# A change to a kernel

A Trainium2 kernel in raw Bass. Each change is traced through the code before it is run; then its result is given, and at the end why.

## The inputs

The reference program's inputs, by name, type and shape:

~~~text
x: float32 [6250, 256]
src: int32 [200000]
dst: int32 [200000]
L0_gnn_W: float32 [256, 256]
L0_gnn_a_l: float32 [1, 4, 64]
L0_gnn_a_r: float32 [1, 4, 64]
L0_mix_Wqkv: float32 [1536, 256]
L0_mix_Wout: float32 [256, 512]
L0_mix_bout: float32 [256]
L0_ffn_gate_w: float32 [256, 8]
L0_ffn_gate_b: float32 [8]
L0_ffn_w1: float32 [8, 256, 1024]
L0_ffn_b1: float32 [8, 1024]
L0_ffn_w2: float32 [8, 1024, 256]
L0_ffn_b2: float32 [8, 256]
~~~

## The kernel

This version passes the check below. Parts that the changes do not touch are left out, as marked.

~~~python
from contextlib import ExitStack
import concourse.bass as bass
from concourse import mybir
F32 = mybir.dt.float32
I32 = mybir.dt.int32
BF16 = mybir.dt.bfloat16
ALU = mybir.AluOpType
ACT = mybir.ActivationFunctionType
AX = mybir.AxisListType.X
RMAX = bass.bass_isa.ReduceOp.max
ds = bass.ds
P = 128
NODES, D, EDGES = 6250, 256, 200000
HEADS, HD = 4, 64
MH, INNER = 8, 512
EXPERTS, FF = 8, 1024
CAP = -(-5 * NODES // (4 * EXPERTS))
ALPHA, EPS = 0.2, 1e-5
NT = -(-NODES // P)
CT = 7
CH = NT // CT
LAST = NODES - (NT - 1) * P
KC = D // P
ROW = D + HEADS
# ... lines 25 to 28 left out
COLS = 1 << LB
SHORT = EDGES // P
REST = EDGES - SHORT * P
GT, HT = 8, 4
GROUPS = -(-EDGES // (GT * P))
ET = GROUPS * GT
RING = 4
# ... lines 36 to 38 left out
AHEAD = STEPS + HOTS - NT - GROUPS
# ... lines 40 to 45 left out
PRIME = 16
def setup_consts(nc, m):
    ctx = ExitStack()
    with ctx:
        made = ctx.enter_context(nc.semaphore("c_made"))
        block = ctx.enter_context(nc.Block())
        @block.gpsimd
        def _(pool):
            nc.gpsimd.memset(m.ident[:, :], 0.0).then_inc(made, 1)
            nc.gpsimd.memset(m.ones[:, :], 1.0)
            nc.gpsimd.memset(m.tri[:, :], 1.0).then_inc(made, 1)
            nc.gpsimd.memset(m.zeros[:, :], 0.0)
            nc.gpsimd.iota(m.lane[:, :], [[0, 1]], base=0, channel_multiplier=1)
            nc.gpsimd.iota(m.iota[:, :], [[1, P]], base=0, channel_multiplier=0,
                           allow_small_or_imprecise_dtypes=True)
            nc.gpsimd.iota(m.iota_row[:, :], [[1, STEPS + HOTS]], base=0, channel_multiplier=0,
                           allow_small_or_imprecise_dtypes=True)
            pool.wait_ge(made, 2)
            nc.gpsimd.affine_select(out=m.ident[:, :], in_=m.ident[:, :], compare_op=ALU.not_equal, fill=1.0,
                                    base=0, pattern=[[-1, P]], channel_multiplier=1)
            nc.gpsimd.affine_select(out=m.tri[:, :], in_=m.tri[:, :], compare_op=ALU.is_ge, fill=0.0,
                                    base=0, pattern=[[1, P]], channel_multiplier=-1)
def node_rows(nc, m, x, W, a_l, a_r, slots):
    ctx = ExitStack()
    with ctx:
        sem = lambda n: ctx.enter_context(nc.semaphore(n))
        sb = lambda n, s, d=F32: ctx.enter_context(nc.sbuf_tensor(n, s, d))
        x_in = [sem(f"n_x{g}") for g in range(CH)]
        w_in, a_in = sem("n_w"), sem("n_a")
        link_v, var_ok, std_ok = sem("n_link"), sem("n_var"), sem("n_std")
        xn_ok, xt_ok, xs_ok, saved = sem("n_xn"), sem("n_xt"), sem("n_xs"), sem("n_saved")
        h_ok, h_copied, cleared = sem("n_h"), sem("n_hc"), sem("n_clr")
# ... lines 78 to 100 left out
        block = ctx.enter_context(nc.Block())
        @block.sync
        def _(sp):
# ... lines 104 to 124 left out
        def _(dve):
            n = [0]
            def link(ins):
# ... lines 128 to 134 left out
            LINKS = 7
# ... lines 136 to 196 left out
        def _(act):
            with act.Fori(0, CH) as g:
                act.wait_ge(var_ok, g + 1)
                nc.scalar.activation(std[:, :], rstd[:, :], ACT.Sqrt).then_inc(std_ok, 1)
                for k in range(CT):
                    act.wait_ge(xt_ok, g * CT + k + 1)
                    act.wait_ge(h_ok, g * CT)
                    act.wait_ge(saved, g)
                    nc.scalar.activation(xs[:, k, :], psx[k % 2][:, 0:D], ACT.Copy).then_inc(xs_ok, 1)
                    if k >= 1:
                        act.wait_ge(h_ok, g * CT + k)
                        nc.scalar.activation(hc[:, k - 1, :], psh[(k - 1) % 2][:, 0:D], ACT.Copy).then_inc(h_copied, 1)
                act.wait_ge(h_ok, g * CT + CT)
                nc.scalar.activation(hc[:, CT - 1, :], psh[(CT - 1) % 2][:, 0:D], ACT.Copy).then_inc(h_copied, 1)
        @block.tensor
        def _(pe):
            pe.wait_ge(w_in, 16)
            with pe.Fori(0, CH) as g:
                for k in range(CT + 1):
                    if k < CT:
                        pe.wait_ge(xn_ok, g * CT + k + 1)
                        pe.wait_ge(xs_ok, g * CT + max(k - 1, 0))
                        for c in range(KC):
                            last = nc.tensor.transpose(psx[k % 2][:, c * P:(c + 1) * P], xn[:, k, c * P:(c + 1) * P],
                                                       m.ident[:, :])
                        last.then_inc(xt_ok, 1)
                    if k >= 1:
                        pe.wait_ge(xs_ok, g * CT + k)
                        pe.wait_ge(h_copied, g * CT + max(k - 2, 0))
                        for c in range(KC):
                            last = nc.tensor.matmul(psh[(k - 1) % 2][:, 0:D], xs[:, k - 1, c * P:(c + 1) * P],
                                                    w_sb[:, c, :], start=c == 0, stop=c == KC - 1)
                        last.then_inc(h_ok, 1)
        @block.gpsimd
        def _(pool):
            with pool.Fori(0, CH) as g:
                pool.wait_ge(row_out, 16 * g)
                pool.sem_inc(m.held, 1)
                nc.gpsimd.memset(row[:, :, 0:D], 0.0).then_inc(cleared, 1)
                pool.wait_ge(xs_ok, (g + 1) * CT)
                nc.gpsimd.tensor_copy(m.xt_all[:, ds(g * CT * D, CT * D)],
                                      xs[:, :, :].rearrange("p t c -> p (t c)")).then_inc(saved, 1)
            pool.wait_ge(hr_max, 1)
            nc.gpsimd.partition_all_reduce(top[:, :], peak[:, :], P, RMAX).then_inc(all_max, 1)
def edge_sort(nc, m, src, dst, Wqkv, Wout, bout):
    ctx = ExitStack()
    with ctx:
        sem = lambda n: ctx.enter_context(nc.semaphore(n))
        sb = lambda n, s, d=F32: ctx.enter_context(nc.sbuf_tensor(n, s, d))
        loaded, stage_done, turned = sem("s_load"), sem("s_stage"), sem("s_turn")
# ... lines 247 to 250 left out
        turn = sb("s_turns", [P, 8])
# ... lines 252 to 255 left out
        below = sb("s_below", [P, NT + 1, 2])
# ... lines 257 to 264 left out
        w_in, w_turned, w_copied, w_ready = sem("k_win"), sem("k_wturn"), sem("k_wcopy"), sem("k_wready")
# ... lines 266 to 276 left out
        scale = sb("k_scalesb", [P, 2 * MH])
        power = sb("k_power", [P, 2 * MH])
        ps_k, ps_v, ps_dots = m.ps[4:6], m.ps[6], m.ps[7]
        m_in, m_made, m_taken, cleared = sem("k_min"), sem("k_mmade"), sem("k_mtaken"), sem("k_clr")
        xs_ok, mixed, based = sem("k_xs"), sem("k_mixed"), sem("k_based")
        PAIRS = INNER // P
# ... lines 283 to 295 left out
        block = ctx.enter_context(nc.Block())
        @block.gpsimd
        def _(pool):
# ... lines 299 to 304 left out
            with pool.Fori(0, KVT // 2) as g:
                for q in range(2):
# ... lines 307 to 310 left out
                    link = n * 3 + (PRIME + 2)
# ... lines 312 to 328 left out
        def _(act):
# ... lines 330 to 336 left out
            with act.Fori(0, KVT // 2) as g:
                for q in range(2):
# ... lines 339 to 343 left out
                    for part, (src_ps, dst_sb, off, read) in enumerate(((ps_v, v_sb[q], 1, v_read),
# ... lines 345 to 347 left out
                        for h in range(MH):
                            at = slice(off * INNER + h * HD, off * INNER + (h + 1) * HD)
# ... lines 350 to 364 left out
            nc.scalar.activation(mixer.rearrange("p k d -> p (k d)"), m.ps[6][:, :], ACT.Copy,
                                 scale=1.0 / NODES).then_inc(m_taken, 1)
# ... lines 367 to 379 left out
        def _(sp):
            sp.dma_start(w_nat[:, :, :], Wqkv[INNER:3 * INNER, :].rearrange("(j p) c -> p j c", p=P)).then_inc(w_in, 16)
            sp.dma_start(b_row[:, :], bout.rearrange("(a n) -> a n", a=1)).then_inc(m_in, 16)
            sp.wait_ge(stage_done, 2)
            for t, d in ((src_sb, src), (dst_sb, dst)):
                sp.dma_start(t[:, 0:SHORT], d[0:SHORT * P].rearrange("(p f) -> p f", p=P)).then_inc(loaded, 16)
                sp.dma_start(t[0:REST, SHORT:SHORT + 1],
                             d[SHORT * P:EDGES].rearrange("(p f) -> p f", f=1)).then_inc(loaded, 16)
            sp.wait_ge(w_turned, 4)
            sp.dma_start(wq, Wqkv[0:INNER, :].rearrange("(j p) c -> p j c", p=P)).then_inc(m_in, 16)
            sp.dma_start(wo, Wout.rearrange("(k p) f -> p k f", p=P)).then_inc(m_in, 16)
        @block.vector
        def _(dve):
# ... lines 393 to 457 left out
            fin = keys[cur[0]]
# ... lines 459 to 468 left out
            rows = ET * P // COLS
# ... lines 470 to 479 left out
            dve.wait_ge(turned, 4 * len(turns) + 1)
# ... lines 481 to 492 left out
            dve.wait_ge(turned, 4 * len(turns) + 2)
# ... lines 494 to 512 left out
        def _(pe):
            pe.sem_inc(kv_ok, PRIME)
            pe.sem_inc(dots_ok, PRIME - 1)
            pe.wait_ge(w_in, 16)
# ... lines 517 to 578 left out
            pe.sem_inc(mixed, PRIME)
            pe.wait_ge(cleared, 1)
# ... lines 581 to 588 left out
            for at, (count, which) in enumerate(turns):
                pe.wait_ge(stage_done, count)
                for q in range(4):
# ... lines 592 to 595 left out
                    last.then_inc(turned, 1)
# ... lines 597 to 600 left out
            nc.tensor.matmul(m.ps[4][:, 0:NT + 1], m.ones[:, :], belows[:, :], start=True,
                             stop=True).then_inc(turned, 1)
            pe.wait_ge(stage_done, marks["rows"])
# ... lines 604 to 606 left out
            last.then_inc(turned, 1)
def attention_steps(nc, m):
    ctx = ExitStack()
    with ctx:
        sem = lambda n: ctx.enter_context(nc.semaphore(n))
        sb = lambda n, s, d=F32: ctx.enter_context(nc.sbuf_tensor(n, s, d))
        tile_base = sb("e_base", [P, NT + 1])
        index_ok = sem("e_index")
        landed = [sem(f"e_land{r}") for r in range(RING)]
        arrived = sem("e_arrived")
        rows = sb("e_rows", [P, RING * GT * ROW])
        index = [sb(f"e_index{r}", [P, GT], I32) for r in range(RING)]
        rel_ok, hot_ok, turned_ok, back_ok, src_ok = (sem(f"e_{n}") for n in ("rel", "hot", "turned", "back", "src"))
        link_s, raw_ok, exp_ok, msg_ok, summed, taken = (sem(f"e_{n}") for n in
# ... lines 621 to 629 left out
        block = ctx.enter_context(nc.Block())
# ... lines 631 to 633 left out
        def _(sp):
            with sp.Fori(0, GROUPS // RING) as n:
                for s in range(RING):
                    sp.wait_ge(landed[s], (n + 1) * (16 * GT))
                    sp.sem_inc(arrived, 1)
            sp.sem_inc(arrived, AHEAD)
        @block.gpsimd
        def _(pool):
            with pool.Fori(0, GROUPS // RING) as n:
                for s in range(RING):
                    need = pool.value_load(m.needed[0:1, ds(n * RING + s, 1)], min_val=0, max_val=STEPS)
                    pool.wait_ge(msg_ok, need * 2 + PRIME)
                    nc.gpsimd.tensor_copy(index[s][:, :],
                                          m.dst_of[:, ds((n * RING + s) * GT, GT)]).then_inc(index_ok, 1)
                    pool.wait_ge(index_ok, n * RING + (s + 1))
                    pool.sem_inc(m.held, 1)
                    for t in range(GT):
                        at = (s * GT + t) * ROW
                        nc.gpsimd.indirect_dma_start(
                            out=rows[:, at:at + ROW], out_offset=None, in_=m.table,
                            in_offset=bass.IndirectOffsetOnAxis(ap=index[s][:, t:t + 1], axis=0),
                        ).then_inc(landed[s], 16)
        @block.vector
        def _(dve):
            for s in (rel_ok, hot_ok, link_s, raw_ok, msg_ok, taken):
                dve.sem_inc(s, PRIME)
            nc.vector.tensor_scalar(tile_base[:, :], m.iota[:, 0:NT + 1], float(P), None, ALU.mult).then_inc(rel_ok, 1)
            dve.wait_ge(rel_ok, PRIME + 1)
# ... lines 662 to 664 left out
            def one_hot(n, b, i, buf):
# ... lines 666 to 670 left out
                nc.vector.tensor_tensor(hot[:, buf, :].rearrange("p (t e) -> p t e", e=P),
                                        m.iota[:, :].unsqueeze(1).to_broadcast([P, GT, P]),
                                        rel[:, :].unsqueeze(2).to_broadcast([P, GT, P]),
                                        ALU.is_equal).then_inc(hot_ok, 1)
            def logits(n, part):
                dve.wait_ge(src_ok, done(n))
                dve.wait_ge(exp_ok, done(n - 1))
                nc.vector.tensor_reduce(vals[:, :, :], by_value, AX, ALU.add).then_inc(link_s, 1)
                dve.wait_ge(link_s, n * 3 + (PRIME + 1))
                nc.vector.tensor_tensor(raw[:, :, :], part[:, :, D:ROW], vals[:, :, 0:HEADS], ALU.add).then_inc(link_s, 1)
                dve.wait_ge(link_s, n * 3 + (PRIME + 2))
                nc.vector.scalar_tensor_tensor(out=raw[:, :, :], in0=raw[:, :, :], scalar=ALPHA, in1=raw[:, :, :],
                                               op0=ALU.mult, op1=ALU.max).then_inc(link_s, 1)
                dve.wait_ge(link_s, n * 3 + (PRIME + 3))
# ... lines 685 to 690 left out
            def messages(n, part, buf):
                dve.wait_ge(exp_ok, done(n))
                for h in range(2):
                    t = slice(h * HT, (h + 1) * HT)
                    nc.vector.tensor_tensor(msg[:, buf, t, 0:D].rearrange("p t (h d) -> p t h d", h=HEADS),
                                            part[:, t, 0:D].rearrange("p t (h d) -> p t h d", h=HEADS),
                                            msg[:, buf, t, D:ROW].unsqueeze(3).to_broadcast([P, HT, HEADS, HD]),
                                            ALU.mult).then_inc(msg_ok, 1)
            def take(n, b, buf):
                dve.wait_ge(summed, done(n))
                dve.wait_ge(taken, done(n - 1))
                nc.vector.tensor_tensor(m.acc[:, ds(b * ROW, ROW)], m.acc[:, ds(b * ROW, ROW)], ps_out[buf][:, 0:ROW],
                                        ALU.add).then_inc(taken, 1)
# ... lines 704 to 725 left out
        def _(act):
            for s in (back_ok, exp_ok):
                act.sem_inc(s, PRIME)
            def back(n):
                act.wait_ge(src_ok, done(n - 1))
                for h in range(2):
                    act.wait_ge(turned_ok, n * 2 + (PRIME + h + 1))
                    nc.scalar.activation(hot_tr[:, h * HT * P:(h + 1) * HT * P], ps_hot[h][:, :],
                                         ACT.Copy).then_inc(back_ok, 1)
            def exponentials(n, buf):
                act.wait_ge(raw_ok, done(n))
                act.wait_ge(summed, done(n - 2))
                nc.scalar.activation(msg[:, buf, :, D:ROW], raw[:, :, :], ACT.Exp).then_inc(exp_ok, 1)
            back(0)
            back(1)
            exponentials(0, 0)
            with act.Fori(0, STEPS // PASS) as g:
                for k in range(PASS):
                    n = g * PASS + k
                    exponentials(n + 1, (k + 1) % 2)
                    back(n + 2)
        @block.tensor
        def _(pe):
            for s in (turned_ok, src_ok, summed):
                pe.sem_inc(s, PRIME - 1 if s is summed else PRIME)
# ... lines 751 to 754 left out
            def turn(n, buf):
                pe.wait_ge(hot_ok, done(n))
                pe.wait_ge(back_ok, done(n - 1, 2))
                for h in range(2):
                    for t in range(HT):
                        at = (h * HT + t) * P
                        ins = nc.tensor.transpose(ps_hot[h][:, t * P:(t + 1) * P], hot[:, buf, at:at + P],
                                                  m.ident[:, :])
                    ins.then_inc(turned_ok, 1)
            def look_up(n, b):
# ... lines 765 to 767 left out
                for t in range(GT):
                    ins = nc.tensor.matmul(ps_src[:, t * w:(t + 1) * w], hot_tr[:, t * P:(t + 1) * P],
                                           m.src_parts[:, ds(b * w, w)], start=True, stop=True)
                ins.then_inc(src_ok, 1)
            def sums(n, hot_buf, buf):
                pe.wait_ge(taken, done(n - 2))
                for h in range(2):
                    pe.wait_ge(msg_ok, n * 2 + (PRIME + h + 1))
                    for t in range(h * HT, (h + 1) * HT):
                        ins = nc.tensor.matmul(ps_out[buf][:, 0:ROW], hot[:, hot_buf, t * P:(t + 1) * P],
                                               msg[:, buf, t, :], start=t == 0, stop=t == GT - 1)
                ins.then_inc(summed, 1)
            turn(0, 0)
            look_up(0, pe.value_load(m.tile_at[0:1, 1:2], min_val=0, max_val=NT))
            turn(1, 1)
            with pe.Fori(0, STEPS // PASS) as g:
                for k in range(PASS):
                    n = g * PASS + k
# ... lines 786 to 797 stand in the diff
        link_v, xn_ok, xt_ok, xts_ok, lg_ok, lg_read, saved = (sem(f"m_{n}") for n in
                                                                ("link", "xn", "xt", "xts", "lg", "lgr", "saved"))
        xs = sb("m_xssb", [P, CT, D])
        xn = sb("m_xnsb", [P, CT, D])
        xts = sb("m_xtsb", [P, CT, D])
        link_d = sem("m_linkd")
        den = sb("m_den", [P, CT, HEADS])
        stats = sb("m_stats", [P, CT, 6])
        mv = sb("m_mv", [P, CT, 2])
        var = sb("m_varsb", [P, CT])
        std = sb("m_stdsb", [P, CT])
        rstd = sb("m_rstd", [P, CT])
        logits = sb("m_logits", [P, NT * EXPERTS])
        lg = logits[:, :].rearrange("p (t e) -> p t e", e=EXPERTS)
        big = lambda n: sb(n, [P, NT, EXPERTS])
        pick, wide, excl, ones_t = big("m_pick"), big("m_wide"), big("m_excl"), sb("m_onest", [P, NT])
        total = big("m_total")
        small = lambda n: sb(n, [P, NT])
        peak, first, prob, pos, kept, here, base, far = (small(f"m_{n}") for n in
                                                         ("peak", "first", "prob", "pos", "kept", "here", "base", "far"))
        order = sb("m_order", [P, EXPERTS])
        real = sb("m_real", [P, 1])
        to_slot = sb("m_toslot", [P, NT], I32)
        gate, exp_ok, count_ok, routed = sem("m_gate"), sem("m_exp"), sem("m_count"), sem("m_routed")
        idx = sb("m_idx", [P, CT], I32)
        idx_ok, src_ok, sent = sem("m_idx"), sem("m_src"), sem("m_sent")
        block = ctx.enter_context(nc.Block())
        @block.sync
# ... lines 826 to 831 stand in the diff
            with pe.Fori(0, CH) as g:
                for t in range(CT + 1):
                    if t < CT:
                        pe.wait_ge(xn_ok, g * CT + t + 1)
                        pe.wait_ge(xts_ok, g * CT + max(t - 1, 0))
                        for k in range(KC):
                            last = nc.tensor.transpose(m.ps[2 + t % 2][:, k * P:(k + 1) * P],
                                                       xn[:, t, k * P:(k + 1) * P], m.ident[:, :])
                        last.then_inc(xt_ok, 1)
                    if t >= 1:
                        q = t - 1
                        pe.wait_ge(xts_ok, g * CT + t)
                        pe.wait_ge(lg_read, g * CT + max(q - 1, 0))
                        for k in range(KC):
                            nc.tensor.matmul(m.ps[4 + q % 2][:, 0:EXPERTS], xts[:, q, k * P:(k + 1) * P], g_w[:, k, :],
                                             start=k == 0, stop=False)
                        nc.tensor.matmul(m.ps[4 + q % 2][:, 0:EXPERTS], m.ones[0:1, :], g_row[0:1, :], start=False,
                                         stop=True).then_inc(lg_ok, 1)
            pe.wait_ge(routed, 1)
            nc.tensor.matmul(m.ps[6][:, 0:NT * EXPERTS], m.tri[:, :], pick[:, :, :].rearrange("p t e -> p (t e)"),
# ... lines 852 to 855 left out
        def _(act):
            with act.Fori(0, CH) as g:
                act.wait_ge(var_ok, g + 1)
                nc.scalar.activation(std[:, :], var[:, :], ACT.Sqrt).then_inc(std_ok, 1)
                for t in range(CT + 1):
                    if t < CT:
                        act.wait_ge(xt_ok, g * CT + t + 1)
                        act.wait_ge(lg_ok, g * CT)
                        nc.scalar.activation(xts[:, t, :], m.ps[2 + t % 2][:, 0:D], ACT.Copy).then_inc(xts_ok, 1)
                    if t >= 1:
                        act.wait_ge(lg_ok, g * CT + t)
                        nc.scalar.activation(logits[:, ds((g * CT + (t - 1)) * EXPERTS, EXPERTS)],
                                             m.ps[4 + (t - 1) % 2][:, 0:EXPERTS], ACT.Copy).then_inc(lg_read, 1)
            act.wait_ge(gate, 5)
            nc.scalar.activation(wide[:, :, :], wide[:, :, :], ACT.Exp).then_inc(exp_ok, 1)
            with act.Fori(0, CH) as g:
                act.wait_ge(sent, g * (16 * CT))
                act.wait_ge(saved, CH)
                nc.scalar.activation(xs[:, :, :].rearrange("p t d -> p (t d)"), m.xt_all[:, ds(g * CT * D, CT * D)],
                                     ACT.Copy).then_inc(src_ok, 1)
        @block.vector
        def _(dve):
            LINKS = 3
            with dve.Fori(0, CH) as g:
                acc = m.acc[:, ds(g * CT * ROW, CT * ROW)].rearrange("p (t c) -> p t c", c=ROW)
                nc.vector.tensor_scalar(den[:, :, :], acc[:, :, D:ROW], 1e-37, None, ALU.max).then_inc(link_d, 1)
# ... lines 882 to 884 left out
                nc.vector.tensor_tensor(acc[:, :, 0:D].rearrange("p t (h d) -> p t h d", h=HEADS),
                                        acc[:, :, 0:D].rearrange("p t (h d) -> p t h d", h=HEADS),
                                        den[:, :, :].unsqueeze(3).to_broadcast([P, CT, HEADS, HD]),
                                        ALU.mult).then_inc(link_d, 1)
                dve.wait_ge(link_d, g * 3 + 3)
                nc.vector.tensor_tensor(acc[:, :, 0:D], acc[:, :, 0:D],
                                        m.xt_all[:, ds(g * CT * D, CT * D)].rearrange("p (t c) -> p t c", c=D),
                                        ALU.add).then_inc(added, 1)
                dve.wait_ge(added, g + 1)
                dve.sem_inc(m.held, 1)
# ... lines 895 to 897 left out
                dve.wait_ge(link_v, g * LINKS + 1)
                dve.sem_inc(m.held, 1)
# ... lines 900 to 902 left out
                dve.wait_ge(link_v, g * LINKS + 2)
                nc.vector.tensor_scalar(var[:, :], mv[:, :, 1], EPS, None, ALU.add).then_inc(var_ok, 1)
                dve.wait_ge(std_ok, g + 1)
                nc.vector.reciprocal(rstd[:, :], std[:, :]).then_inc(link_v, 1)
                dve.wait_ge(link_v, g * LINKS + 3)
                dve.wait_ge(xt_ok, g * CT)
                dve.wait_ge(saved, g)
                for t in range(CT):
                    nc.vector.tensor_scalar(xn[:, t, :], m.acc[:, ds((g * CT + t) * ROW, D)], mv[:, t, 0:1],
                                            rstd[:, t:t + 1], ALU.subtract, ALU.mult).then_inc(xn_ok, 1)
# ... lines 913 to 930 left out
            nc.vector.tensor_scalar(pick[:, NT - 1, :], pick[:, NT - 1, :], real[:, 0:1], None,
                                    ALU.mult).then_inc(routed, 1)
# ... lines 933 to 957 left out
            then(nc.vector.tensor_scalar(pos[:, :], pos[:, :], float(CAP - 1), 0.0, ALU.min, ALU.max))
            then(nc.vector.tensor_tensor(pos[:, :], pos[:, :], base[:, :], ALU.add))
            nc.vector.tensor_copy(m.from_slot[:, :], pos[:, :]).then_inc(routed, 1)
        @block.gpsimd
        def _(pool):
            with pool.Fori(0, CH) as g:
                pool.wait_ge(xn_ok, (g + 1) * CT)
                pool.sem_inc(m.held, 1)
                nc.gpsimd.tensor_copy(m.xt_all[:, ds(g * CT * D, CT * D)],
                                      xn[:, :, :].rearrange("p t d -> p (t d)")).then_inc(saved, 1)
            pool.wait_ge(routed, 2)
            with pool.Fori(0, CH) as g:
                pool.wait_ge(sent, g * (16 * CT))
                pool.sem_inc(m.held, 1)
                nc.gpsimd.tensor_copy(idx[:, :], to_slot[:, ds(g * CT, CT)]).then_inc(idx_ok, 1)
                pool.wait_ge(idx_ok, g + 1)
                pool.wait_ge(src_ok, g + 1)
                pool.sem_inc(m.held, 1)
                for t in range(CT):
                    nc.gpsimd.indirect_dma_start(
                        out=slots, out_offset=bass.IndirectOffsetOnAxis(ap=idx[:, t:t + 1], axis=0),
# ... lines 979 to 984 stand in the diff
        sem = lambda n: ctx.enter_context(nc.semaphore(n))
        sb = lambda n, s, d=F32: ctx.enter_context(nc.sbuf_tensor(n, s, d))
        ST = -(-CAP // P)
        FULL = CAP // P
        TAIL = CAP - FULL * P
        FT = FF // P
        size = lambda j: P if j < FULL else TAIL
        halves = [(0, 512), (512, CAP - 512)]
        b_in, b_turned, b_ok = sem("f_bin"), sem("f_bturn"), sem("f_bok")
        loaded = [sem(f"f_load{q}") for q in range(2)]
        stored = [sem(f"f_store{q}") for q in range(2)]
        turned, turned_ok, mid, mid_ok, y_ok, y_out = (sem(f"f_{n}") for n in
                                                       ("turn", "turnok", "mid", "midok", "y", "yout"))
# ... lines 998 to 1162 stand in the diff
            sp.dma_start(out[(NT - 1) * P:NODES, :], m.x_sum[0:LAST, NT - 1, 0:D]).then_inc(left, 16)
            sp.wait_ge(left, 16 * (CH + 1))
class Memory:
    def __init__(self, nc, ctx):
        def sb(n, s, d=F32):
            return ctx.enter_context(nc.sbuf_tensor(n, s, d))
        self.ident = sb("ident", [P, P])
        self.ones = sb("ones", [P, P])
        self.tri = sb("tri", [P, P])
        self.zeros = sb("zeros", [P, INNER])
        self.lane = sb("lane", [P, 1], I32)
        self.iota = sb("iota", [P, P])
        self.iota_row = sb("iota_row", [1, STEPS + HOTS])
        self.acc = sb("acc", [P, (NT + 1) * ROW])
        self.x_all = self.acc[:, 0:(NT + 1) * D]
        self.x_sum = self.acc[:, 0:NT * ROW].rearrange("p (t c) -> p t c", c=ROW)
        self.hlr = sb("hlr", [P, (NT + 1) * 2 * HEADS])
        self.src_parts = sb("src_parts", [P, (NT + 1) * 2 * HEADS * PARTS], BF16)
        self.group_at = sb("group_at", [1, STEPS + HOTS + 1], I32)
        self.tile_at = sb("tile_at", [1, STEPS + HOTS + 1], I32)
        self.plan = sb("plan", [1, STEPS], I32)
        self.needed = sb("needed", [1, GROUPS], I32)
        self.weight = sb("weight", [P, NT])
        self.from_slot = sb("from_slot", [P, NT], I32)
        self.ps = [ctx.enter_context(nc.psum_tensor(f"ps{i}", [P, 512], F32)) for i in range(8)]
        self.held = ctx.enter_context(nc.semaphore("held"))
def gps_layer(nc, x, src, dst, W, a_l, a_r, Wqkv, Wout, bout, gate_w, gate_b, w1, b1, w2, b2, out):
    table = nc.dram_tensor("node_table", [NT * P, ROW], F32).ap()
    slots = nc.dram_tensor("expert_slots", [EXPERTS * CAP, D], F32).ap()
    results = nc.dram_tensor("expert_results", [EXPERTS * CAP, D], F32).ap()
    ctx = ExitStack()
    with ctx:
        m = Memory(nc, ctx)
        m.table = table
        setup_consts(nc, m)
        with nc.sbuf_tensor("xt_all", [P, (NT + 2) * D], F32) as m.xt_all:
            node_rows(nc, m, x, W, a_l, a_r, slots)
            with nc.sbuf_tensor("src_of", [P, ET + (AHEAD + 1) * GT], F32) as m.src_of, \
# ... lines 1201 to 1208 stand in the diff
def kernel(**inputs):
    import numpy as _np
    import concourse.bacc as _bacc
    from concourse import mybir as _mybir
    from concourse.bass_utils import run_bass_kernel_spmd as _run
    nc = _bacc.Bacc("TRN2", target_bir_lowering=False, num_devices=1)
    arrays, args = {}, []
    for name in _INS:
        a = _np.ascontiguousarray(inputs[name])
        arrays[f"in_{name}"] = a
        args.append(nc.dram_tensor(f"in_{name}", a.shape, _mybir.dt.from_np(a.dtype), kind="ExternalInput").ap())
# ... lines 1220 to 1222 left out
    return r.results[0]["out_x"]
~~~

## The check

Each version is built for the chip and then run in the instruction-level simulator with its race detector on. The run must end, and the outputs must be finite and agree with the reference within bounds. A version can fail by a data race, a semaphore race, a deadlock, NaN or inf, wrong values, a read of memory that it has not written, or a refusal by the build. The simulator fills memory that was never written with NaN and refuses most reads of bytes that still belong to an earlier tile. The race detector takes semaphore waits and drains, with what follows from them, as order. Queue order serves between TensorE's matmuls and transposes, except in the row-tile case below; on another engine it does not order a compute instruction's write after an earlier compute instruction's read, whatever the distance. It also counts as data races, when nothing orders them, two engines on one PSUM bank and 32-partition quadrant, reads included; two matmuls from different row tiles of one tiling mode into one bank and quadrant; and two Pool instructions in which different Q7 cores both read or both write the same 16 partitions, the cores being counted from each operand's start partition. A wait on an engine's compute instruction covers its earlier compute instructions. Most reads of SBUF or PSUM bytes last written under another tensor's name are refused, padding included.

## Change 1, to the kernel above

~~~diff
--- before.py
+++ after.py
@@ -786,12 +786,12 @@
                     look_up(n + 1, tile_of(n + 1))
                     turn(n + 2, (k + 2) % HOTS)
                     sums(n, k, k % 2)
-def sum_and_route(nc, m, gate_w, gate_b, slots):
+def sum_and_route(nc, m, gate_w, gate_b, w1, w2, slots):
     ctx = ExitStack()
     with ctx:
         sem = lambda n: ctx.enter_context(nc.semaphore(n))
         sb = lambda n, s, d=F32: ctx.enter_context(nc.sbuf_tensor(n, s, d))
-        w_in = sem("m_win")
+        w_in, early = sem("m_win"), sem("m_early")
         g_w = sb("m_gw", [P, KC, EXPERTS])
         g_row = sb("m_grow", [1, EXPERTS])
         added, var_ok, std_ok = sem("m_added"), sem("m_var"), sem("m_std")
@@ -826,6 +826,9 @@
         def _(sp):
             sp.dma_start(g_w[:, :, :], gate_w.rearrange("(k p) e -> p k e", p=P)).then_inc(w_in, 16)
             sp.dma_start(g_row[:, :], gate_b.rearrange("(a n) -> a n", a=1)).then_inc(w_in, 16)
+            for q in range(2):
+                load_expert(sp, m, w1, w2, q, q, early)
+            sp.wait_ge(early, 64)
         @block.tensor
         def _(pe):
             pe.wait_ge(w_in, 32)
@@ -979,6 +982,9 @@
                         in_=xs[:, t, :], in_offset=None, bounds_check=EXPERTS * CAP - 1,
                         oob_is_err=False).then_inc(sent, 16)
             pool.wait_ge(sent, 16 * NT)
+def load_expert(sp, m, w1, w2, e, q, loaded):
+    sp.dma_start(m.w1_sb[q][:, :, :], w1[ds(e, 1), :, :].rearrange("e (k p) f -> p (e k) f", p=P)).then_inc(loaded, 16)
+    sp.dma_start(m.w2_sb[q][:, :, :], w2[ds(e, 1), :, :].rearrange("e (f p) d -> p (e f) d", p=P)).then_inc(loaded, 16)
 def experts(nc, m, slots, w1, b1, w2, b2, results):
     ctx = ExitStack()
     with ctx:
@@ -998,165 +1004,186 @@
         b1_nat = sb("f_b1n", [EXPERTS * FT, P])
         b1_t = sb("f_b1t", [P, EXPERTS * FT])
         b2_row = sb("f_b2", [1, EXPERTS * D])
-        w1_sb = [sb(f"f_w1{q}", [P, KC, FF]) for q in range(2)]
-        w2_sb = [sb(f"f_w2{q}", [P, FT, D]) for q in range(2)]
-        rows = [sb(f"f_rows{q}", [P, ST, D]) for q in range(2)]
+        rows, y_sb = ([m.xt_all[:, at * ST * D:(at + 1) * ST * D].rearrange("p (j d) -> p j d", d=D)
+                       for at in places] for places in ((0, 1), (2, 3)))
         rows_t = [sb(f"f_rowst{q}", [P, KC, CAP]) for q in range(2)]
         hidden = sb("f_hidden", [P, FT, CAP])
-        y_sb = [sb(f"f_y{q}", [P, ST, D]) for q in range(2)]
+        PAIRS = EXPERTS // 2
+        MIDS = 2 * FT
         block = ctx.enter_context(nc.Block())
         @block.sync
         def _(sp):
-            sp.dma_start(b1_nat[:, :], b1.rearrange("e (f p) -> (e f) p", p=P)).then_inc(b_in, 16)
-            sp.dma_start(b2_row[:, :], b2.rearrange("e d -> (e d)").rearrange("(a n) -> a n", a=1)).then_inc(b_in, 16)
+            def load_rows(e, q):
+                sp.dma_start(rows[q][:, 0:FULL, :], slots[ds(e * CAP, FULL * P), :].rearrange(
+                    "(j p) d -> p j d", p=P)).then_inc(loaded[q], 16)
+                sp.dma_start(rows[q][0:TAIL, FULL, :], slots[ds(e * CAP + FULL * P, TAIL), :]).then_inc(loaded[q], 16)
             def store(e, q):
-                sp.wait_ge(y_out, (e + 1) * ST)
+                sp.wait_ge(y_out, e * ST + (PRIME + ST))
                 sp.dma_start(results[ds(e * CAP, FULL * P), :].rearrange("(j p) d -> p j d", p=P),
                              y_sb[q][:, 0:FULL, :]).then_inc(stored[q], 16)
                 sp.dma_start(results[ds(e * CAP + FULL * P, TAIL), :],
                              y_sb[q][0:TAIL, FULL, :]).then_inc(stored[q], 16)
-            with sp.Fori(0, EXPERTS // 2) as pair:
+            for q in range(2):
+                sp.sem_inc(stored[q], PRIME)
+                sp.sem_inc(loaded[q], 32)
+                load_rows(q, q)
+            sp.dma_start(b1_nat[:, :], b1.rearrange("e (f p) -> (e f) p", p=P)).then_inc(b_in, 16)
+            sp.dma_start(b2_row[:, :], b2.rearrange("e d -> (e d)").rearrange("(a n) -> a n", a=1)).then_inc(b_in, 16)
+            with sp.Fori(0, PAIRS - 1) as pair:
                 for q in range(2):
                     e = pair * 2 + q
-                    sp.wait_ge(y_ok, pair * (2 * ST))
-                    sp.dma_start(w1_sb[q][:, :, :], w1[ds(e, 1), :, :].rearrange("e (k p) f -> p (e k) f", p=P)
-                                 ).then_inc(loaded[q], 16)
-                    sp.dma_start(w2_sb[q][:, :, :], w2[ds(e, 1), :, :].rearrange("e (f p) d -> p (e f) d", p=P)
-                                 ).then_inc(loaded[q], 16)
-                    sp.dma_start(rows[q][:, 0:FULL, :], slots[ds(e * CAP, FULL * P), :].rearrange(
-                        "(j p) d -> p j d", p=P)).then_inc(loaded[q], 16)
-                    sp.dma_start(rows[q][0:TAIL, FULL, :], slots[ds(e * CAP + FULL * P, TAIL), :]).then_inc(loaded[q], 16)
-                for q in range(2):
-                    store(pair * 2 + q, q)
+                    sp.wait_ge(y_ok, e * ST + (PRIME + ST))
+                    load_rows(e + 2, q)
+                    load_expert(sp, m, w1, w2, e + 2, q, loaded[q])
+                    store(e, q)
             for q in range(2):
-                sp.wait_ge(stored[q], 32 * (EXPERTS // 2))
+                store(EXPERTS - 2 + q, q)
+            for q in range(2):
+                sp.wait_ge(stored[q], PRIME + 32 * PAIRS)
         @block.tensor
         def _(pe):
+            pe.sem_inc(y_ok, PRIME)
+            def turn(e, q, j):
+                pe.wait_ge(turned_ok, e * ST + (PRIME + j - 1))
+                n = size(j)
+                for k in range(KC):
+                    last = nc.tensor.transpose(m.ps[j % 2][:, k * P:k * P + n], rows[q][0:n, j, k * P:(k + 1) * P],
+                                               m.ident[0:n, 0:n])
+                last.then_inc(turned, 1)
+            def expert(pair, q, turn_next):
+                e = pair * 2 + q
+                pe.wait_ge(turned_ok, e * ST + (PRIME + ST))
+                for s, (at, w) in enumerate(halves):
+                    for f in range(FT):
+                        n = s * FT + f
+                        pe.wait_ge(mid_ok, e * MIDS + (PRIME + n - 3))
+                        for k in range(KC):
+                            last = nc.tensor.matmul(m.ps[2 + n % 4][:, 0:w], m.w1_sb[q][:, k, f * P:(f + 1) * P],
+                                                    rows_t[q][:, k, at:at + w], start=k == 0, stop=k == KC - 1)
+                        last.then_inc(mid, 1)
+                if turn_next:
+                    pe.wait_ge(loaded[1 - q], (pair + q) * 64 + 64)
+                for j in range(ST):
+                    n = size(j)
+                    if turn_next:
+                        turn(e + 1, 1 - q, j)
+                    pe.wait_ge(mid_ok, e * MIDS + (PRIME + (FT if (j + 1) * P <= halves[0][1] else MIDS)))
+                    pe.wait_ge(y_out, e * ST + (PRIME + j - 1))
+                    for f in range(FT):
+                        nc.tensor.matmul(m.ps[6 + j % 2][0:n, 0:D], hidden[:, f, j * P:j * P + n],
+                                         m.w2_sb[q][:, f, :], start=f == 0, stop=False)
+                    nc.tensor.matmul(m.ps[6 + j % 2][0:n, 0:D], m.ones[0:1, 0:n], b2_row[0:1, ds(e * D, D)],
+                                     start=False, stop=True).then_inc(y_ok, 1)
             pe.wait_ge(b_in, 32)
-            nc.tensor.transpose(m.ps[0][:, 0:EXPERTS * FT], b1_nat[:, :],
+            nc.tensor.transpose(m.ps[2][:, 0:EXPERTS * FT], b1_nat[:, :],
                                 m.ident[0:EXPERTS * FT, 0:EXPERTS * FT]).then_inc(b_turned, 1)
+            pe.wait_ge(loaded[0], 64)
+            for j in range(ST):
+                turn(0, 0, j)
             pe.wait_ge(b_ok, 1)
-            with pe.Fori(0, EXPERTS // 2) as pair:
-                for q in range(2):
-                    e = pair * 2 + q
-                    pe.wait_ge(loaded[q], (pair + 1) * 64)
-                    for j in range(ST):
-                        pe.wait_ge(turned_ok, e * ST + max(j - 1, 0))
-                        n = size(j)
-                        for k in range(KC):
-                            last = nc.tensor.transpose(m.ps[j % 2][:, k * P:k * P + n],
-                                                       rows[q][0:n, j, k * P:(k + 1) * P], m.ident[0:n, 0:n])
-                        last.then_inc(turned, 1)
-                    pe.wait_ge(turned_ok, (e + 1) * ST)
-                    for f in range(FT):
-                        for s, (at, w) in enumerate(halves):
-                            n = 2 * f + s
-                            pe.wait_ge(mid_ok, e * (2 * FT) + max(n - 3, 0))
-                            for k in range(KC):
-                                last = nc.tensor.matmul(m.ps[2 + n % 4][:, 0:w], w1_sb[q][:, k, f * P:(f + 1) * P],
-                                                        rows_t[q][:, k, at:at + w], start=k == 0, stop=k == KC - 1)
-                            last.then_inc(mid, 1)
-                    pe.wait_ge(mid_ok, (e + 1) * (2 * FT))
-                    for j in range(ST):
-                        n = size(j)
-                        pe.wait_ge(y_out, e * ST + max(j - 1, 0))
-                        for f in range(FT):
-                            nc.tensor.matmul(m.ps[6 + j % 2][0:n, 0:D], hidden[:, f, j * P:j * P + n],
-                                             w2_sb[q][:, f, :], start=f == 0, stop=False)
-                        nc.tensor.matmul(m.ps[6 + j % 2][0:n, 0:D], m.ones[0:1, 0:n], b2_row[0:1, ds(e * D, D)],
-                                         start=False, stop=True).then_inc(y_ok, 1)
+            with pe.Fori(0, PAIRS - 1) as pair:
+                expert(pair, 0, True)
+                expert(pair, 1, True)
+            expert(PAIRS - 1, 0, True)
+            expert(PAIRS - 1, 1, False)
         @block.scalar
         def _(act):
+            act.sem_inc(mid_ok, PRIME)
             act.wait_ge(b_turned, 1)
-            nc.scalar.activation(b1_t[:, :], m.ps[0][:, 0:EXPERTS * FT], ACT.Copy).then_inc(b_ok, 1)
+            nc.scalar.activation(b1_t[:, :], m.ps[2][:, 0:EXPERTS * FT], ACT.Copy).then_inc(b_ok, 1)
             act.wait_ge(b_ok, 1)
-            with act.Fori(0, EXPERTS // 2) as pair:
-                for q in range(2):
-                    e = pair * 2 + q
-                    act.wait_ge(y_ok, e * ST)
+            with act.Fori(0, EXPERTS) as e:
+                act.wait_ge(y_ok, e * ST + PRIME)
+                for s, (at, w) in enumerate(halves):
                     for f in range(FT):
-                        for s, (at, w) in enumerate(halves):
-                            n = 2 * f + s
-                            act.wait_ge(mid, e * (2 * FT) + (n + 1))
-                            act.sem_inc(m.held, 1)
-                            nc.scalar.activation(hidden[:, f, at:at + w], m.ps[2 + n % 4][:, 0:w], ACT.Relu,
-                                                 bias=b1_t[:, ds(e * FT + f, 1)]).then_inc(mid_ok, 1)
+                        n = s * FT + f
+                        act.wait_ge(mid, e * MIDS + (n + 1))
+                        act.sem_inc(m.held, 1)
+                        nc.scalar.activation(hidden[:, f, at:at + w], m.ps[2 + n % 4][:, 0:w], ACT.Relu,
+                                             bias=b1_t[:, ds(e * FT + f, 1)]).then_inc(mid_ok, 1)
         @block.vector
         def _(dve):
-            with dve.Fori(0, EXPERTS // 2) as pair:
-                for q in range(2):
-                    e = pair * 2 + q
-                    for j in range(ST):
-                        n = size(j)
-                        dve.wait_ge(turned, e * ST + (j + 1))
-                        nc.vector.tensor_copy(rows_t[q][:, :, j * P:j * P + n],
-                                              m.ps[j % 2][:, 0:KC * P].rearrange("p (k s) -> p k s", k=KC)[:, :, 0:n]
-                                              ).then_inc(turned_ok, 1)
-                    dve.wait_ge(stored[q], pair * 32)
-                    for j in range(ST):
-                        n = size(j)
-                        dve.wait_ge(y_ok, e * ST + (j + 1))
-                        dve.sem_inc(m.held, 1)
-                        nc.vector.tensor_copy(y_sb[q][0:n, j, :], m.ps[6 + j % 2][0:n, 0:D]).then_inc(y_out, 1)
+            for s in (turned_ok, y_out):
+                dve.sem_inc(s, PRIME)
+            def take_turned(e, q, j):
+                n = size(j)
+                dve.wait_ge(turned, e * ST + (j + 1))
+                nc.vector.tensor_copy(rows_t[q][:, :, j * P:j * P + n],
+                                      m.ps[j % 2][:, 0:KC * P].rearrange("p (k s) -> p k s", k=KC)[:, :, 0:n]
+                                      ).then_inc(turned_ok, 1)
+            def expert(pair, q, turn_next):
+                e = pair * 2 + q
+                dve.wait_ge(stored[q], pair * 32 + PRIME)
+                for j in range(ST):
+                    n = size(j)
+                    if turn_next:
+                        take_turned(e + 1, 1 - q, j)
+                    dve.wait_ge(y_ok, e * ST + (PRIME + j + 1))
+                    nc.vector.tensor_copy(y_sb[q][0:n, j, :], m.ps[6 + j % 2][0:n, 0:D]).then_inc(y_out, 1)
+            for j in range(ST):
+                take_turned(0, 0, j)
+            with dve.Fori(0, PAIRS - 1) as pair:
+                expert(pair, 0, True)
+                expert(pair, 1, True)
+            expert(PAIRS - 1, 0, True)
+            expert(PAIRS - 1, 1, False)
 def combine(nc, m, results, out):
     ctx = ExitStack()
     with ctx:
         sem = lambda n: ctx.enter_context(nc.semaphore(n))
         sb = lambda n, s, d=F32: ctx.enter_context(nc.sbuf_tensor(n, s, d))
         FMAX = 3.4028234e38
-        landed = [sem(f"o_land{t}") for t in range(CT)]
-        free, idx_ok, link_v, cleared, left = sem("o_free"), sem("o_idx"), sem("o_link"), sem("o_clr"), sem("o_left")
-        added = sem("o_added")
-        idx = sb("o_idxsb", [P, CT], I32)
-        y = sb("o_y", [P, CT, D])
-        safe = sb("o_safe", [P, 2, D])
-        inf = sb("o_inf", [P, 2, D])
-        fin = sb("o_fin", [P, D], I32)
+        landed = [[sem(f"o_land{q}{t}") for t in range(CT)] for q in range(2)]
+        idx_ok, weighed, link_v, added, left = (sem(f"o_{n}") for n in ("idx", "weighed", "link", "added", "left"))
+        idx = [sb(f"o_idx{q}", [P, CT], I32) for q in range(2)]
+        y = [sb(f"o_y{q}", [P, CT, D]) for q in range(2)]
+        safe = sb("o_safe", [P, CT, D])
+        below = sb("o_below", [P, CT, D])
+        finite = sb("o_finite", [P, CT, D], I32)
         block = ctx.enter_context(nc.Block())
         @block.gpsimd
         def _(pool):
-            with pool.Fori(0, CH) as g:
-                pool.wait_ge(added, g * CT)
-                pool.sem_inc(m.held, 1)
-                nc.gpsimd.tensor_copy(idx[:, :], m.from_slot[:, ds(g * CT, CT)]).then_inc(idx_ok, 1)
+            for g in range(CH):
+                q = g % 2
+                if g >= 2:
+                    pool.wait_ge(added, g - 1)
+                nc.gpsimd.tensor_copy(idx[q][:, :], m.from_slot[:, g * CT:(g + 1) * CT]).then_inc(idx_ok, 1)
                 pool.wait_ge(idx_ok, g + 1)
-                pool.sem_inc(m.held, 1)
                 for t in range(CT):
                     nc.gpsimd.indirect_dma_start(
-                        out=y[:, t, :], out_offset=None, in_=results,
-                        in_offset=bass.IndirectOffsetOnAxis(ap=idx[:, t:t + 1], axis=0)).then_inc(landed[t], 16)
+                        out=y[q][:, t, :], out_offset=None, in_=results,
+                        in_offset=bass.IndirectOffsetOnAxis(ap=idx[q][:, t:t + 1], axis=0)).then_inc(landed[q][t], 16)
+        @block.scalar
+        def _(act):
+            for g in range(CH):
+                for t in range(CT):
+                    act.wait_ge(landed[g % 2][t], (g // 2 + 1) * 16)
+                    nc.scalar.activation(y[g % 2][:, t, :], y[g % 2][:, t, :], ACT.Copy,
+                                         scale=m.weight[:, g * CT + t:g * CT + t + 1]).then_inc(weighed, 1)
         @block.vector
         def _(dve):
-            LINKS = 5
-            with dve.Fori(0, CH) as g:
-                for t in range(CT):
-                    n = g * CT + t
-                    dve.wait_ge(landed[t], (g + 1) * 16)
-                    dve.wait_ge(added, n)
-                    nc.vector.memset(safe[:, 0, :], 0.0)
-                    nc.vector.tensor_scalar(y[:, t, :], y[:, t, :], m.weight[:, ds(n, 1)], None,
-                                            ALU.mult).then_inc(link_v, 1)
-                    dve.wait_ge(link_v, n * LINKS + 1)
-                    nc.vector.tensor_scalar(fin[:, :], y[:, t, :], 0.0, 0.0, ALU.mult, ALU.is_equal)
-                    nc.vector.tensor_scalar(inf[:, 0, :], y[:, t, :], FMAX, 1e4, ALU.is_gt, ALU.mult)
-                    nc.vector.tensor_scalar(inf[:, 1, :], y[:, t, :], -FMAX, -1e4, ALU.is_lt,
-                                            ALU.mult).then_inc(link_v, 1)
-                    dve.wait_ge(link_v, n * LINKS + 2)
-                    dve.sem_inc(m.held, 1)
-                    nc.vector.copy_predicated(safe[:, 0, :], fin[:, :], y[:, t, :])
-                    nc.vector.tensor_tensor(inf[:, 0, :], inf[:, 0, :], inf[:, 1, :], ALU.add).then_inc(link_v, 1)
-                    dve.wait_ge(link_v, n * LINKS + 3)
-                    nc.vector.tensor_tensor(safe[:, 0, :], safe[:, 0, :], inf[:, 0, :], ALU.add).then_inc(link_v, 1)
-                    dve.wait_ge(link_v, n * LINKS + 4)
-                    nc.vector.tensor_tensor(m.acc[:, ds(n * ROW, D)], m.acc[:, ds(n * ROW, D)], safe[:, 0, :],
-                                            ALU.add).then_inc(added, 1)
-                    nc.vector.engine_nop().then_inc(link_v, 1)
+            LINKS = 3
+            for g in range(CH):
+                q = g % 2
+                dve.wait_ge(weighed, (g + 1) * CT)
+                nc.vector.tensor_scalar(finite[:, :, :], y[q][:, :, :], 0.0, 0.0, ALU.mult, ALU.is_equal)
+                nc.vector.tensor_scalar(safe[:, :, :], y[q][:, :, :], FMAX, 1e4, ALU.is_gt, ALU.mult)
+                nc.vector.tensor_scalar(below[:, :, :], y[q][:, :, :], -FMAX, -1e4, ALU.is_lt,
+                                        ALU.mult).then_inc(link_v, 1)
+                dve.wait_ge(link_v, g * LINKS + 1)
+                nc.vector.tensor_tensor(safe[:, :, :], safe[:, :, :], below[:, :, :], ALU.add).then_inc(link_v, 1)
+                dve.wait_ge(link_v, g * LINKS + 2)
+                nc.vector.copy_predicated(safe[:, :, :], finite[:, :, :], y[q][:, :, :]).then_inc(link_v, 1)
+                dve.wait_ge(link_v, g * LINKS + 3)
+                x = m.x_sum[:, g * CT:(g + 1) * CT, 0:D]
+                nc.vector.tensor_tensor(x, x, safe[:, :, :], ALU.add).then_inc(added, 1)
+                dve.wait_ge(added, g + 1)
         @block.sync
         def _(sp):
             rows = out[0:(NT - 1) * P, :].rearrange("(t p) c -> p t c", p=P)
             for g in range(CH):
                 n = CT if g < CH - 1 else CT - 1
-                sp.wait_ge(added, (g + 1) * CT)
+                sp.wait_ge(added, g + 1)
                 sp.dma_start(rows[:, g * CT:g * CT + n, :],
                              m.x_sum[:, g * CT:g * CT + n, 0:D]
                              ).then_inc(left, 16)
@@ -1201,8 +1228,12 @@
                     nc.sbuf_tensor("dst_of", [P, ET], I32) as m.dst_of:
                 edge_sort(nc, m, src, dst, Wqkv, Wout, bout)
                 attention_steps(nc, m)
-            sum_and_route(nc, m, gate_w, gate_b, slots)
-        experts(nc, m, slots, w1, b1, w2, b2, results)
+            with nc.sbuf_tensor("w1_a", [P, KC, FF], F32) as w1_a, nc.sbuf_tensor("w1_b", [P, KC, FF], F32) as w1_b, \
+                    nc.sbuf_tensor("w2_a", [P, FF // P, D], F32) as w2_a, \
+                    nc.sbuf_tensor("w2_b", [P, FF // P, D], F32) as w2_b:
+                m.w1_sb, m.w2_sb = (w1_a, w1_b), (w2_a, w2_b)
+                sum_and_route(nc, m, gate_w, gate_b, w1, w2, slots)
+                experts(nc, m, slots, w1, b1, w2, b2, results)
         combine(nc, m, results, out)
 _INS = ["x", "src", "dst", "L0_gnn_W", "L0_gnn_a_l", "L0_gnn_a_r", "L0_mix_Wqkv", "L0_mix_Wout", "L0_mix_bout",
         "L0_ffn_gate_w", "L0_ffn_gate_b", "L0_ffn_w1", "L0_ffn_b1", "L0_ffn_w2", "L0_ffn_b2"]
~~~

### Trace

**1. The diff, in order.**
- `sum_and_route` takes `w1, w2`, gains semaphore `early`, and its SP stream loads experts 0 and 1 into `m.w1_sb`, `m.w2_sb`.
- `load_expert` is a new helper with two DMAs, 32 on the given semaphore.
- `experts`: `rows` and `y_sb` become views of `m.xt_all`. SP prefetches. PE interleaves next-expert transposes (`ps[0:2]`) with output matmuls (`ps[6:8]`). The b1 transpose moves to `ps[2]`. The mid loop goes half-major. `y_ok`, `mid_ok`, `turned_ok`, `y_out`, `stored`, `loaded` are primed.
- `combine`: Python loops, doubled `idx` and `y`, weighting moved to ScalarE, whole-group VectorE operations.
- `gps_layer`: four weight tensors now span both phases, and `xt_all` stays live through `experts`.

**2. Sizes.** NT=49, CH=CT=7, CAP=977, ST=8, FULL=7, TAIL=81, FT=8, MIDS=16, PAIRS=4. The views take columns 0..8191 of `xt_all`, which has 51·256=13056. Rows occupy 0..4095 and y 4096..8191, so they are disjoint.

**3. Space in `experts`, bytes per partition.** The shared tensors are `acc` 52000, `hlr` 1600, the constants about 4.1 KB, and the plan rows near 5 KB. With `src_parts` near 2400 (PARTS is not printed), they come to about 65.4 KB. `xt_all` is 52224 and the weights are 4·8192=32768. Locals are 512+256+8192+15632+31264=55856. The sum is about 206.3 KB against about 208 KiB (about 212,800), so about 6.5 KB remain. `sum_and_route` has about 31 KB of locals instead and is smaller.

**4. Early weights.** Four DMAs give 64, and `sp.wait_ge(early, 64)` needs all four. Later readers are in the next block. The names read (`w1_a` and the others) are the names written. The bytes underneath belonged to tensors of earlier blocks, which had ended.

**5. Old content of `xt_all`.** Could the first row load overwrite something still read? Its last readers are the ScalarE copies with `src_ok`. Pool waits `src_ok`, g+1, and `sent` to 16·NT before the block ends, so nothing is pending. The tail tile is loaded and read only at `0:TAIL` (n=81), so no unwritten partition is read.

**6. `loaded`.** SP adds 32, then two row DMAs add 32. PE's `wait_ge(loaded[0], 64)` therefore needs both rows. Expert(0,0) waits `loaded[1]`≥64, and expert(0,1) waits `loaded[0]`≥128, where the second 64 comes from `load_rows(2,0)` and `load_expert(2)`. At the end, expert(3,0) waits `loaded[1]`≥256=64+3·64, which is reached. Increments for a later expert are issued only after a `y_ok` that PE posts past the earlier wait, so no partial mixture meets a value.

The Trainium skill, on its DMA page, says a DMA semaphore should be dedicated and 0 at its first DMA use. `loaded` and `stored` start at 32 and 16. Does that break the count? Both primes are multiples of 16, placed by the issuing engine before its own DMAs. Every wait is a full total. The counting holds; whether a builder check objects is not printed, and this remains a residual doubt.

**7. Overwriting of rows and weights.** SP waits `y_ok`≥e·8+24, meaning all eight outputs of e. MATMULs complete in order, so expert e's reads of `rows[q]`, `w1_sb[q]`, `w2_sb[q]` are finished before `load_rows(e+2, q)`.

**8. Transposes.** `turn(e,q,j)` waits `turned_ok`≥8e+15+j. For e=0, j=0 that is 15, met by the prime. For e=1, j=0 it is 23, meaning seven copies (j=0..6), and bank 0 was last used by j=6. For j=1 it is 24, meaning bank 1's j=7 was copied. VectorE writes `rows_t[1-q]` after `turned`, which PE posts behind expert e-1's mid matmuls, the previous readers. That closes both hazards.

**9. Mid phase.** PE waits `mid_ok`≥16e+16+n-3. n=0 gives 13 and n=4 gives 17, so the first mid was read before bank 2 is reused. For e=1, n=0 the value is 29, meaning 13 mids, and bank 2 was last n=12. The n=15 case reuses bank 5 after n=11: 28 at e=0, twelve done. ScalarE walks the same `s`, `f` order. The b1 transpose in `ps[2]` is followed by `pe.wait_ge(b_ok, 1)` before any mid, and ScalarE's bias read follows `act.wait_ge(b_ok, 1)`.

**10. `hidden`.** For j=0..3, (j+1)·128≤512 gives the first 8 mids: all eight f of columns 0..511. For j=4..7 all 16 are required. ScalarE overwrites only after `y_ok`≥8e+16, that is, all outputs of e-1. The reordering of halves is therefore what the early start at 8 needs, and it is present.

**11. Outputs.** PE waits `y_out`≥8e+15+j: j=2 at e=0 is 17, so bank 6 was read. VectorE waits `y_ok`≥8e+17+j. `y_sb[q]` is reused at `stored[q]`≥32·pair+16; pair=3 gives 112=16+3·32, experts 0, 2 and 4 stored. The removed `held` increment had no waiter in any printed line.

**12. Could the interleaving lock up?** PE in expert e needs loads that SP issues in iteration e-1, after `y_ok` of e-1. SP's preceding store waits `y_out` of e-2. VectorE in e waits the store of e-2, issued before. Within j, PE turns first and VectorE takes first, so every wait points backwards. Both sides end with `turn_next` false for expert 7. SP's final wait is 16+128=144, four stores of 32 plus the prime.

**13. `combine`, Pool.** At g=2 it waits `added`≥1, group 0 finished. That covers `idx[0]` (its DMAs had landed), ScalarE's in-place write and VectorE's last read of `y[0]`. At g=6 it waits 5, group 4. `idx_ok` orders each index copy before its gathers.

**14. `combine`, ScalarE.** `landed[q][t]` is per buffer and tile, so each has one DMA in flight; g=6 waits 64, the fourth. The scale is a `[P, 1]` fp32 SBUF operand, which the ACTIVATE form allows. The product matches the old multiplication, with non-finite values preserved in kind.

**15. `combine`, VectorE.** The link counts are 3g+1..3g+3. Finite, safe and below are written, and the single increment on the last covers them. The add, the predicated copy and the final add each wait. In the next group, `safe` was read by an add covered by `added`≥g+1; `finite` and `below` readers were covered by links 3 and 2. Is the arithmetic equal? Finite elements take y over the zero, infinities keep ±1e4, NaN gives 0. It is the same as before. SP waits `added`≥g+1, one increment per group now, and stores 7, then 6 tiles plus the last.

**16. Weighing.** No order or value fault appears. The riskiest new access is `load_rows(e + 2, q)` and `load_expert` into buffers of the running pipeline, closed by `sp.wait_ge(y_ok, e * ST + (PRIME + ST))`. Residual doubts are the primed DMA semaphores and the margin of about 6.5 KB. The forecast is a pass.

Verdict before the run: it passes the check (chance of passing: 82 in 100).

### Result

The version passed the check.

## Why change 1 passed

A near version failed with a semaphore race:

~~~text
SemaphoreRace: Pool (I-5192) increments semaphore 199:o_land0 from 16 to 32 and is not ordered after Activation (I-5334)'s wait for it >= 16, which can be met by Pool (I-5169) (incremented it to 16) and also by this update: on hardware the wait may pass after either.
~~~

From that version to this one:

~~~diff
--- before.py
+++ after.py
@@ -1134,5 +1134,5 @@
         sb = lambda n, s, d=F32: ctx.enter_context(nc.sbuf_tensor(n, s, d))
         FMAX = 3.4028234e38
-        landed = [sem(f"o_land{t}") for t in range(CT)]
+        landed = [[sem(f"o_land{q}{t}") for t in range(CT)] for q in range(2)]
         idx_ok, weighed, link_v, added, left = (sem(f"o_{n}") for n in ("idx", "weighed", "link", "added", "left"))
         idx = [sb(f"o_idx{q}", [P, CT], I32) for q in range(2)]
@@ -1153,10 +1153,10 @@
                     nc.gpsimd.indirect_dma_start(
                         out=y[q][:, t, :], out_offset=None, in_=results,
-                        in_offset=bass.IndirectOffsetOnAxis(ap=idx[q][:, t:t + 1], axis=0)).then_inc(landed[t], 16)
+                        in_offset=bass.IndirectOffsetOnAxis(ap=idx[q][:, t:t + 1], axis=0)).then_inc(landed[q][t], 16)
         @block.scalar
         def _(act):
             for g in range(CH):
                 for t in range(CT):
-                    act.wait_ge(landed[t], (g + 1) * 16)
+                    act.wait_ge(landed[g % 2][t], (g // 2 + 1) * 16)
                     nc.scalar.activation(y[g % 2][:, t, :], y[g % 2][:, t, :], ACT.Copy,
                                          scale=m.weight[:, g * CT + t:g * CT + t + 1]).then_inc(weighed, 1)
~~~

The place most likely to break is `combine`, now double-buffered. Pool gates its gathers on other engines only with `if g >= 2: pool.wait_ge(added, g - 1)`, so groups 0 and 1 can be in flight together. What keeps this right is one semaphore per buffer and tile: `.then_inc(landed[q][t], 16)` against `act.wait_ge(landed[g % 2][t], (g // 2 + 1) * 16)`.

The near version had one `landed[t]` for both buffers. Its message says Pool I-5192 raises `o_land0` from 16 to 32, unordered after Activation I-5334's wait for >= 16, which I-5169 also meets. These are likely the gathers of tile 0 in groups 1 and 0.

In the passing version, group 1 raises `landed[1][0]`. The next increment of `landed[0][0]` is group 2's, after `added` >= 1. That follows VectorE's `dve.wait_ge(weighed, (g + 1) * CT)`, which needs 7 ScalarE activations, hence ScalarE's earlier wait at 16.

The deciding rule is behind the message: no later update may also meet a wait when it is ordered neither after that wait nor after the increments that the wait counted. The Trainium skill's DMA page gives the chip reason: a DMA's 16 increments arrive engine by engine, so two in flight on one semaphore can meet a threshold before the first has fully landed.

The trace in hindsight. The forecast was right. Steps 13 and 14 together decide it: group 2 waits for `added` at 1, and `landed[q][t]` has "one DMA in flight". Step 14 does not spell out that groups 0 and 1 overlap without a gate, and step 16 names the expert loads as riskiest, while the near version failed in `combine`. Step 3 rests on left-out values: `STEPS`, `HOTS` and `PARTS` are not printed, so "near 5 KB", "near 2400" and the margin of about 6.5 KB are estimates. The pass settles that the build found space and that the primed `loaded` and `stored` were accepted there. It does not settle the DMA page's rule that a DMA semaphore be 0 at first use; a chip with them primed was not run.

To carry over. When a change double-buffers DMA targets, check whether the next buffer's DMA can be issued with no order after the consumer's wait on the previous one and none after the previous DMA's completion; if so, and that wait counts only the previous buffer's DMA, give each buffer its own completion semaphore, with thresholds counted per buffer, or add such an order.
